# A change to a kernel

A Trainium2 kernel in raw Bass. Each change is traced through the code before it is run; then its result is given, and at the end why.

## The inputs

From the reference program:

~~~python
kernel_name = 'mk_hybrid_d1_jaxref_r8_c68f3c'
~~~

The reference program's inputs, by name, type and shape:

~~~text
L0_attn_a_x: float32 [4, 512, 128]
L0_attn_a_norm_w: float32 [2, 128]
L0_attn_a_in_proj_w: float32 [2, 512, 128]
L0_attn_a_conv_w: float32 [2, 256, 4]
L0_attn_a_conv_b: float32 [2, 256]
L0_attn_a_x_proj_w: float32 [2, 40, 256]
L0_attn_a_dt_w: float32 [2, 256, 8]
L0_attn_a_dt_b: float32 [2, 256]
L0_attn_a_A_log: float32 [2, 256, 16]
L0_attn_a_Dp: float32 [2, 256]
L0_attn_a_out_w: float32 [2, 128, 256]
L0_attn_b_Wq: float32 [128, 64]
L0_attn_b_Wk: float32 [128, 64]
L0_attn_b_Wg1: float32 [128, 16]
L0_attn_b_Wg2: float32 [16, 64]
L0_attn_b_Wv: float32 [128, 128]
L0_attn_b_Wg: float32 [128, 128]
L0_attn_b_bg: float32 [128]
L0_attn_b_Wo: float32 [128, 128]
L0_ffn_gate_w: float32 [8, 128]
L0_ffn_w1: float32 [8, 128, 512]
L0_ffn_b1: float32 [8, 512]
L0_ffn_w2: float32 [8, 512, 128]
L0_ffn_b2: float32 [8, 128]
~~~

## The kernel

This version passes the check below. Parts that the changes do not touch are left out, as marked.

~~~python
from contextlib import ExitStack
import numpy as np
import concourse.bass as bass
from concourse import mybir
P = 128
D = 128
B, SEQ = 4, 512
TOK = B * SEQ
NCH = 4
CH = TOK // NCH
LAYERS = 2
HALVES = 2
NST = 16
DTR = 8
KCONV = 4
BETA = 0.6
QTOK = 1024
SPAN = 64
UNITS = TOK // SPAN
UPB = SEQ // SPAN
GRP = 4
EXP, DFF, CAP = 8, 512, 320
SLOTS = EXP * CAP
NBLK = TOK // P
ST = SLOTS // P
GS = 4
NT = 3
FJ = DFF // P
HEADS, DK, DV = 16, 4, 8
GT = HEADS * DK * DV // P
EPS = 1e-5
FAR = 4096.0
# ... lines 33 to 35 left out
ALU = mybir.AluOpType
ACT = mybir.ActivationFunctionType
AX = mybir.AxisListType
SM = {}
# ... lines 40 to 45 left out
SMALL = _at
C_ID, C_AVG, C_AVG8, C_TRI, C_ONE, C_RAMP, C_EBASE, C_MASK, C_IOTA, C_CENTRE = range(10)
NCONST = 10
XW = 3 * 2 * NST + DTR
GQ, GK, GV, GG, GO, GG1, GEND = 0, 512, 1024, 1536, 1664, 1792, 1808
NORMS = [(True, None), (False, 0), (False, 1), (True, None), (True, None)]
def pieces(e):
    a = e * CAP
    out = []
    while a < (e + 1) * CAP:
        n = min(P - a % P, (e + 1) * CAP - a)
        out.append((a // P, a % P, n, a - e * CAP))
        a += n
    return out
def centred_before(k):
    return sum(c for c, _ in NORMS[:k])
def build(nc, io):
    with ExitStack() as ctx:
        def sb(name, shape, dt=F32):
            return ctx.enter_context(nc.sbuf_tensor(name, shape, dt))
        sems = {}
        def sem(name):
            if name not in sems:
                sems[name] = ctx.enter_context(nc.semaphore(name))
            return sems[name]
        X = sb("X", [P, TOK])
        F = sb("F", [P, 8 * TOK])
        BIG = sb("BIG", [P, 12 * TOK])
        STK = sb("STK", [P, TOK], BF16)
        SEL = sb("SEL", [P, NST, P], BF16)
        AUX = sb("AUX", [P, TOK])
        WIN = sb("WIN", [P, LAYERS, 4 * P])
        XPW = sb("XPW", [P, LAYERS, HALVES, XW])
        DTW = sb("DTW", [P, LAYERS, HALVES * P])
        WOUT = sb("WOUT", [P, LAYERS, HALVES, P])
        SMT = sb("SMT", [P, SMALL])
        CST = sb("CST", [P, NCONST, P])
        NEGA = sb("NEGA", [P, LAYERS * HALVES, NST])
        RTS = sb("RTS", [P, 9, NBLK])
        IDX = sb("IDX", [P, ST], U32)
        A0 = sb("A0", [P, HALVES * NST * (UNITS + 1)])
        PS = ctx.enter_context(nc.psum_tensor("PS", [P, 8, CH], F32))
        ident = CST[:, C_ID, :]
        avg_all = CST[:, C_AVG, :]
        W1 = BIG[:, 0:2 * TOK].rearrange("p (e f) -> p e f", e=EXP)
        W2 = BIG[:, 2 * TOK:4 * TOK].rearrange("p (e j d) -> p e j d", e=EXP, j=FJ)
        RT = AUX[:, 0:10 * P].rearrange("p (i d) -> p i d", d=P)
        def tile(k):
            return BIG[:, (4 + k) * TOK:(5 + k) * TOK]
        XN = tile(7)
        def small(name, k=0):
            return SMT[:, SM[name] + k:SM[name] + k + 1]
        def ch(ap, c):
            return ap[:, c * CH:(c + 1) * CH]
        def flat(ap):
            return ap.rearrange("p a b -> p (a b)")
        xs = F[:, 0:2 * TOK].rearrange("p (m t) -> p m t", m=HALVES)
        zs = F[:, 2 * TOK:4 * TOK].rearrange("p (m t) -> p m t", m=HALVES)
        delta = F[:, 4 * TOK:6 * TOK].rearrange("p (m t) -> p m t", m=HALVES)
        u = F[:, 6 * TOK:8 * TOK].rearrange("p (m t) -> p m t", m=HALVES)
        Y = u
        def slot(par, k):
            return BIG[:, (9 * par + k) * 1024:(9 * par + k + 1) * 1024].rearrange("p (m t) -> p m t", m=HALVES)
        def xpad(par):
            return BIG[:, (9 * par + 7) * 1024:(9 * par + 7) * 1024 + HALVES * (SEQ + 3)].rearrange(
                "p (m t) -> p m t", m=HALVES)
        def split_rest(par):
            return slot(par, 6)[0:96, 0, :]
        def split_mid(par):
            return slot(par, 5)[0:96, 0, :].bitcast(BF16)[:, 0:CH]
        def rank(par):
            return slot(par, 6)[:, 1, :]
        dec = [BIG[:, g * 8192:(g + 1) * 8192].rearrange("p (m j n t) -> p m j n t", m=HALVES, j=GRP, n=NST) for g in (0, 1)]
        state = BIG[:, 16384:18432].rearrange("p (m n t) -> p m n t", m=HALVES, n=NST)
        prod = [BIG[:, 18432 + k * 2048:20480 + k * 2048].rearrange("p (m n t) -> p m n t", m=HALVES, n=NST) for k in (0, 1)]
        rbm = [BIG[0:SPAN + NST, 22528 + k * 1024:23552 + k * 1024] for k in (0, 1)]
        ut = [AUX[0:SPAN + NST, k * 256:(k + 1) * 256] for k in (0, 1)]
        us = [AUX[:, 512 + k * 128:640 + k * 128].rearrange("p (m t) -> p m t", m=HALVES) for k in (0, 1)]
        bt = AUX[0:SPAN, 768:768 + UNITS * NST].rearrange("p (i n) -> p i n", n=NST)
        carry = AUX[:, 1280:1312].rearrange("p (m n) -> p m n", m=HALVES)
        zero_w = AUX[0:SPAN + NST, 1312:1328]
        one_e = BIG[:, 9216:13312].rearrange("p (m t) -> p m t", m=HALVES)
        above = BIG[:, 18432:22528].rearrange("p (m t) -> p m t", m=HALVES)
        a0 = A0[:, :].rearrange("p (m n i) -> p m n i", m=HALVES, n=NST)
        rows_in = F[:, 0:SLOTS].rearrange("p (k d) -> p k d", d=P)
        rows_out = F[:, 3072:3072 + SLOTS].rearrange("p (k d) -> p k d", d=P)
        xdisp = F[:, 6144:6144 + SLOTS]
        hid = [F[:, 8704 + k * FJ * CAP:8704 + (k + 1) * FJ * CAP].rearrange("p (j s) -> p j s", j=FJ) for k in (0, 1)]
        xtok = F[:, 11264:11264 + TOK].rearrange("p (k d) -> p k d", d=P)
        fetched = F[:, 13312:13312 + TOK].rearrange("p (k d) -> p k d", d=P)
        diag = tile(3).rearrange("p (k d) -> p k d", d=P)
        row_hot = tile(0)[:, 0:TOK // 2].bitcast(BF16).rearrange("p (k d) -> p k d", d=P)
        passed = RT[:, 0:3, :].rearrange("p a b -> p (a b)")[:, 0:NBLK * (ST + 1)].rearrange("p (b h) -> p b h", h=ST + 1)
        tile_hot = RT[:, 3:6, :].rearrange("p a b -> p (a b)")[:, 0:NBLK * ST].bitcast(BF16).rearrange(
            "p (b i h) -> p b i h", i=2, h=ST)
# ... lines 141 to 144 left out
        GC = F[:, 8192:8192 + 2 * GT * P + HEADS * DK]
        GW = F[:, 9472:9472 + GEND]
        RED = GC[:, 0:GT * P].rearrange("p (g m) -> p g m", g=GT)
        SPR = GC[:, GT * P:2 * GT * P].rearrange("p (g m) -> p g m", g=GT)
        WG2 = GC[:, 2 * GT * P:2 * GT * P + HEADS * DK]
        token_dram = [nc.dram_tensor(f"tokens{k}", (TOK, D), F32, kind="Internal").ap() for k in (0, 1)]
        result_dram = [nc.dram_tensor(f"results{k}", (TOK, D), F32, kind="Internal").ap() for k in (0, 1)]
        def norm_input(k, c):
            if k == 0:
                return [(sem("x_loaded"), 16)]
            if k == 1:
                return [(sem("norm_out"), c + 1)]
            if k == 2:
                return [(sem("outproj_added"), c + 1)]
            if k == 3:
                return [(sem("moe_added"), c + 1)]
            return [(sem("o_copied"), c // 2 + 1)]
        def norm_buffers(k):
            src = tile(6) if k == 4 else X[:, :]
            dst = X[:, :] if k == 0 else (tile(6) if k == 4 else XN[:, :])
            t = {1: 4, 2: 0}.get(k, 3)
            return src, dst, tile(t), tile(t + 1), tile(t + 2)
        def norm_pe(pe, k):
            src, _, _, sq, _ = norm_buffers(k)
            avg = CST[:, C_AVG8, :] if k == 4 else avg_all
            if NORMS[k][0]:
                for c in range(NCH):
                    for s, v in norm_input(k, c):
                        pe.wait_ge(s, v)
                    pe.matmul(PS[:, c, :], avg, ch(src, c), start=True, stop=True).then_inc(sem("mean_ps"), 1)
            for c in range(NCH):
                pe.wait_ge(sem("squared"), NCH * k + c + 1)
                pe.matmul(PS[:, 4 + c, :], avg, ch(sq, c), start=True, stop=True).then_inc(sem("var_ps"), 1)
# ... lines 178 to 209 left out
        def rows_until(k, h):
            return NT * EXP * k + sum(1 for e in range(EXP) for tl, _, _, _ in pieces(e) if tl <= h)
        def norm_done(k, c=NCH - 1):
            return NCH * k + c + 1
        eps_tile = sb("EPSC", [P, 2])
        eps_col = eps_tile[:, 0:1]
        block = ctx.enter_context(nc.Block())
        @block.sync
        def _(sp):
# ... lines 219 to 221 left out
            sp.dma_start(WIN[:, :, :], io["w_in"]).then_inc(sem("mamba_loaded"), 16)
            sp.dma_start(XPW[:, :, :, :], io["w_x"]).then_inc(sem("mamba_loaded"), 16)
            sp.dma_start(DTW[96:96 + DTR + 1, :, :], io["w_dt"]).then_inc(sem("mamba_loaded"), 16)
            sp.dma_start(WOUT[:, :, :, :], io["w_out"]).then_inc(sem("mamba_loaded"), 16)
# ... lines 226 to 240 left out
            for k in (0, 1):
                for c in range(NCH):
                    sp.wait_ge(sem("token_rows"), NBLK * k + 4 * (c + 1))
                    sp.dma_start(token_dram[k][c * CH:(c + 1) * CH, :].rearrange("(j p) d -> p j d", p=P),
                                 xtok[:, 4 * c:4 * c + 4, :]).then_inc(sem("tokens_stored"), 16)
                sp.wait_ge(sem("scattered"), 16 * ST * (k + 1))
# ... lines 247 to 253 left out
            for c in range(NCH):
                sp.wait_ge(sem("moe_added"), NCH + c + 1)
                sp.dma_start(io["out"][:, c * CH:(c + 1) * CH], ch(X[:, :], c)).then_inc(sem("out_stored"), 16)
            sp.wait_ge(sem("tokens_stored"), 16 * NCH * 2)
            sp.wait_ge(sem("results_zeroed"), 32)
# ... lines 259 to 261 left out
        def _(pool):
# ... lines 263 to 266 left out
            for L in range(LAYERS):
# ... lines 268 to 271 left out
                for par in (0, 1):
                    nc.gpsimd.memset(xpad(par)[:, :, 0:KCONV - 1], 0.0).then_inc(sem("pads_set"), 1)
                    pool.wait_ge(sem("pads_set"), 4 * L + 2 * par + 1)
                    nc.gpsimd.memset(rank(par)[96:P, :], 1.0).then_inc(sem("pads_set"), 1)
                    pool.wait_ge(sem("pads_set"), 4 * L + 2 * par + 2)
                if L == 0:
                    nc.gpsimd.memset(zero_w, 0.0).then_inc(sem("zero_set"), 1)
                def split(c):
                    q = NCH * L + c
                    pool.wait_ge(sem("split_rest"), q + 1)
                    rest, mid = split_rest(c % 2), split_mid(c % 2)
                    part = slice(c * CH, (c + 1) * CH)
                    nc.gpsimd.tensor_copy(mid, rest).then_inc(sem("split_mid"), 1)
                    pool.wait_ge(sem("split_mid"), q + 1)
                    nc.gpsimd.tensor_copy(STK[32:64, part], mid[32:64, :]).then_inc(sem("split_done"), 1)
                    pool.wait_ge(sem("split_done"), 2 * q + 1)
                    nc.gpsimd.tensor_tensor(STK[64:96, part], rest[64:96, :], mid[64:96, :], ALU.subtract).then_inc(sem("split_done"), 1)
                    pool.wait_ge(sem("split_done"), 2 * q + 2)
                def sp_rest(c):
                    part = slice(c * CH, (c + 1) * CH)
                    pool.wait_ge(sem("sp_low"), NCH * L + c + 1)
                    pool.wait_ge(sem("sp_max"), NCH * L + c + 1)
                    nc.gpsimd.tensor_tensor(above[:, :, part], above[:, :, part], delta[:, :, part], ALU.subtract).then_inc(sem("sp_rest"), 1)
                for c in range(NCH - 1):
# ... lines 296 to 301 left out
                def inputs_of(s, base):
                    if not (isinstance(base, int) and base + s < 2):
                        pool.wait_ge(sem("ut_ps"), U0 + base + s - 1)
                    at = (base + s) * SPAN
                    sl = slice(at, at + SPAN) if isinstance(at, int) else bass.ds(at, SPAN)
                    nc.gpsimd.tensor_tensor(us[s % 2], delta[:, :, sl], xs[:, :, sl], ALU.mult).then_inc(sem("us_ready"), 1)
                def rows_of_b(s, base):
                    if not (isinstance(base, int) and base + s < 2):
                        pool.wait_ge(sem("v1_ps"), U0 + base + s - 1)
                        pool.wait_ge(sem("ut_ps"), U0 + base + s)
                    row = bt[:, base + s, :] if isinstance(base, int) else bt[:, bass.ds(base + s, 1), :].rearrange("p a n -> p (a n)")
                    nc.gpsimd.tensor_tensor(rbm[s % 2][0:SPAN, :].rearrange("p (n t) -> p n t", n=NST),
                                            CST[0:SPAN, C_MASK, 0:SPAN].unsqueeze(1).to_broadcast([SPAN, NST, SPAN]),
                                            row.unsqueeze(2).to_broadcast([SPAN, NST, SPAN]),
                                            ALU.mult).then_inc(sem("rb_ready"), 1)
                def fold(s, base):
                    p = prod[s % 2]
                    pool.wait_ge(sem("readout"), U0 + base + s + 1)
                    for h in (8, 4):
                        nc.gpsimd.tensor_tensor(p[:, :, 0:h, :], p[:, :, 0:h, :], p[:, :, h:2 * h, :], ALU.add
                                                ).then_inc(sem("folded"), 1)
                        if h == 8:
                            pool.wait_ge(sem("folded"), 2 * (U0 + base + s) + 1)
                def pool_slot(s, base, more=True):
                    if more:
                        inputs_of(s + 2, base)
                        rows_of_b(s + 2, base)
                    if not (isinstance(base, int) and base + s == 0):
                        fold(s - 1, base)
# ... lines 331 to 339 left out
                with pool.Fori(0, B - 1) as b:
                    for s in range(2, UPB + 2):
                        pool_slot(s, UPB * b)
                for s in range(2, UPB):
                    pool_slot(s, UNITS - UPB, s + 2 < UPB)
                fold(UPB - 1, UNITS - UPB)
            for k in (0, 1):
                if k == 0:
# ... lines 348 to 367 left out
        def _(act):
            chain = [0]
            def link(ins):
                chain[0] += 1
                ins.then_inc(sem("act_chain"), 1)
                act.wait_ge(sem("act_chain"), chain[0])
# ... lines 374 to 378 left out
            for L in range(LAYERS):
                norm_act(act, 1 + L)
                act.wait_ge(sem("pads_set"), 4 * (L + 1))
                if L == 0:
                    act.wait_ge(sem("results_zeroed"), 32)
                    act.wait_ge(sem("sel_ready"), 1)
                def inner_out(c):
                    q = NCH * L + c
                    for m in range(HALVES):
                        act.wait_ge(sem("inner_ps"), HALVES * q + m + 1)
                        if c >= 2:
                            act.wait_ge(sem("conv_done"), q - 1)
                        nc.scalar.activation(xpad(c % 2)[:, m, KCONV - 1:], PS[:, m, :], ACT.Copy).then_inc(sem("xb_out"), 1)
                def gate_out(c):
                    for m in range(HALVES):
                        act.wait_ge(sem("z_ps"), HALVES * (NCH * L + c) + m + 1)
                        nc.scalar.activation(ch(zs[:, m, :], c), PS[:, HALVES + m, :], ACT.Silu).then_inc(sem("z_out"), 1)
                def conv_out(c):
                    act.wait_ge(sem("conv_done"), NCH * L + c + 1)
                    nc.scalar.activation(xs[:, :, c * CH:(c + 1) * CH], slot(c % 2, 0), ACT.Silu).then_inc(sem("xs_ready"), 1)
                def small_out(c):
                    q = NCH * L + c
                    act.wait_ge(sem("xproj_ps"), q + 1)
                    nc.scalar.activation(rank(c % 2)[96:96 + DTR, :], PS[96:96 + DTR, 4, :], ACT.Copy).then_inc(sem("rank_ready"), 1)
                    act.wait_ge(sem("bt_ps"), q + 1)
                    nc.scalar.activation(flat(bt[:, UPB * c:UPB * (c + 1), :]), PS[0:SPAN, 5, 0:UPB * NST], ACT.Copy
                                         ).then_inc(sem("bt_ready"), 1)
                def sp_abs(c):
                    act.wait_ge(sem("dt_ps"), NCH * L + c + 1)
                    nc.scalar.activation(delta[:, :, c * CH:(c + 1) * CH], PS[:, 6:8, :], ACT.Abs).then_inc(sem("sp_abs"), 1)
                def sp_max(c):
                    nc.scalar.activation(above[:, :, c * CH:(c + 1) * CH], PS[:, 6:8, :], ACT.Relu).then_inc(sem("sp_max"), 1)
                def sp_exp(c):
                    part = slice(c * CH, (c + 1) * CH)
                    act.wait_ge(sem("sp_abs"), NCH * L + c + 1)
                    nc.scalar.activation(delta[:, :, part], delta[:, :, part], ACT.Exp, scale=-1.0).then_inc(sem("sp_e"), 1)
                def skip_out(c):
                    act.wait_ge(sem("xs_ready"), NCH * L + c + 1)
                    for m in range(HALVES):
                        nc.scalar.activation(Y[:, m, c * CH:(c + 1) * CH], xs[:, m, c * CH:(c + 1) * CH], ACT.Copy,
                                             scale=small("dp", HALVES * L + m)).then_inc(sem("dx_ready"), 1)
                for c in range(NCH):
                    inner_out(c)
                    gate_out(c)
                    if c > 0:
                        small_out(c - 1)
                        sp_abs(c - 1)
                        sp_max(c - 1)
                        skip_out(c - 1)
                    conv_out(c)
                for c in range(NCH - 1):
                    sp_exp(c)
                small_out(NCH - 1)
                sp_abs(NCH - 1)
                sp_exp(NCH - 1)
                for c in range(NCH):
                    part = slice(c * CH, (c + 1) * CH)
                    act.wait_ge(sem("sp_u"), NCH * L + c + 1)
                    act.wait_ge(sem("sp_low"), NCH * L + c + 1)
                    nc.scalar.activation(one_e[:, :, part], one_e[:, :, part], ACT.Ln).then_inc(sem("sp_log"), 1)
                act.wait_ge(sem("dec_zeroed"), 2 * L + 1)
                act.wait_ge(sem("delta_ready"), NCH * L + 1)
                U0 = L * UNITS
                def decays(gpar, part, tok0):
                    for j in range(8):
                        m, n = divmod(8 * part + j, NST)
                        sl = slice(tok0, tok0 + GRP * SPAN) if isinstance(tok0, int) else bass.ds(tok0, GRP * SPAN)
                        ins = nc.scalar.activation(
                            dec[gpar][:, m, :, n, 1:SPAN],
                            delta[:, m, sl].rearrange("p (j t) -> p j t", j=GRP)[:, :, 1:SPAN],
                            ACT.Exp, scale=NEGA[:, HALVES * L + m, n:n + 1])
                    if part == GRP - 1:
                        ins.then_inc(sem("decays_ready"), 1)
                def act_slot(s, base, group=True, turned=True):
                    if turned:
                        act.wait_ge(sem("ut_ps"), U0 + base + s + 3)
                        act.wait_ge(sem("v1_ps"), U0 + base + s + 1)
                        nc.scalar.activation(ut[s % 2], PS[0:SPAN + NST, 6, 0:256], ACT.Copy).then_inc(sem("ut_out"), 1)
                    if group:
                        g = s // GRP + 1
                        if s % GRP == 0 and not (isinstance(base, int) and base + s < GRP):
                            act.wait_ge(sem("state1"), U0 + base + s)
                        decays(g % 2, s % GRP, base * SPAN + g * GRP * SPAN)
                for part in range(GRP):
                    decays(0, part, 0)
                    if part == 0:
                        sp_max(NCH - 1)
                        skip_out(NCH - 1)
                    if part < 2:
                        act.wait_ge(sem("ut_ps"), U0 + part + 1)
                        nc.scalar.activation(ut[part], PS[0:SPAN + NST, 6, 0:256], ACT.Copy).then_inc(sem("ut_out"), 1)
                    if part == 2:
                        act.wait_ge(sem("dec_zeroed"), 2 * L + 2)
                        act.wait_ge(sem("a0_arg"), L + 1)
                        nc.scalar.activation(a0[:, :, :, 0:UNITS], a0[:, :, :, 0:UNITS], ACT.Exp).then_inc(sem("a0_exp"), 1)
                act_slot(0, 0)
                act_slot(1, 0)
                with act.Fori(0, B - 1) as b:
                    for s in range(2, UPB + 2):
                        act_slot(s, UPB * b)
                for s in range(2, UPB):
                    act_slot(s, UNITS - UPB, s < GRP, s + 2 < UPB)
            def moe(k):
                for c in range(NCH):
                    act.wait_ge(sem("centred_ps"), NCH * k + c + 1)
                    nc.scalar.activation(ch(sq_moe, c), PS[:, c, :], ACT.Square).then_inc(sem("moe_squared"), 1)
                act.wait_ge(sem("token_var_ps"), k + 1)
                nc.scalar.activation(RTS[:, 8, :], PS[:, 1, 256:256 + NBLK], ACT.Sqrt, bias=eps_col).then_inc(sem("token_std"), 1)
                act.wait_ge(sem("token_rstd"), k + 1)
                for t in range(NBLK):
                    act.wait_ge(sem("rows_ps"), NCH * k + t // 4 + 1)
                    nc.scalar.activation(xtok[:, t, :], PS[:, 4 + t // 4, t % 4 * P:(t % 4 + 1) * P], ACT.Copy,
                                         scale=RTS[:, 8, t:t + 1]).then_inc(sem("token_rows"), 1)
                act.wait_ge(sem("shifted"), k + 1)
# ... lines 493 to 503 left out
            act.wait_ge(sem("rank16_ps"), 2)
            nc.scalar.activation(tile(5)[0:16, 0:QTOK], flat(PS[0:16, 0:2, :]), ACT.Copy).then_inc(sem("rank16"), 1)
            act.wait_ge(sem("kg_ps"), NCH)
            gates = tile(0)[:, 0:QTOK]
# ... lines 508 to 510 left out
            def copy_o(th):
                act.wait_ge(sem("o_part"), GT * (th + 1))
                nc.scalar.activation(tile(6)[:, th * QTOK:(th + 1) * QTOK], flat(PS[:, 6:8, :]), ACT.Copy
                                     ).then_inc(sem("o_copied"), 1)
            def copy_v(i):
                act.wait_ge(sem("v_ps"), i + 1)
                if i >= 2:
                    act.wait_ge(sem("kv_done"), i - 1)
                nc.scalar.activation(zs[:, 0, (i % 2) * QTOK:(i % 2 + 1) * QTOK], flat(PS[:, 2:4, :]), ACT.Copy
                                     ).then_inc(sem("v_out"), 1)
            copy_v(0)
# ... lines 522 to 524 left out
            for c in range(NCH):
                act.wait_ge(sem("gate_ps"), c + 1)
                nc.scalar.activation(ch(xs[:, 0, :], c), PS[:, 6 + c % 2, :], ACT.Silu, bias=small("bg")).then_inc(sem("gate_out"), 1)
            for i in range(2 * GT):
                if i >= 2:
# ... lines 530 to 536 left out
        def _(dve):
            chain = [0]
            def link(ins):
                chain[0] += 1
                ins.then_inc(sem("dve_chain"), 1)
                dve.wait_ge(sem("dve_chain"), chain[0])
# ... lines 543 to 546 left out
            for L in range(LAYERS):
                norm_dve(dve, 1 + L)
                def sp_low(c):
                    q = NCH * L + c
                    part = slice(c * CH, (c + 1) * CH)
                    dve.wait_ge(sem("sp_e"), q + 1)
                    nc.vector.tensor_scalar(one_e[:, :, part], delta[:, :, part], 1.0, None, ALU.add).then_inc(sem("sp_u"), 1)
                    dve.wait_ge(sem("sp_u"), q + 1)
                    nc.vector.scalar_tensor_tensor(out=delta[:, :, part], in0=one_e[:, :, part], scalar=-1.0, in1=delta[:, :, part],
                                                   op0=ALU.add, op1=ALU.subtract).then_inc(sem("sp_low"), 1)
                for c in range(NCH + 1):
# ... lines 558 to 565 left out
                    if c < NCH:
                        q = NCH * L + c
                        dve.wait_ge(sem("pads_set"), 4 * (L + 1))
                        if c >= 2:
                            dve.wait_ge(sem("xs_ready"), q - 1)
                        for j in range(KCONV):
                            for m in range(HALVES):
                                if j == 0:
                                    dve.wait_ge(sem("xb_out"), HALVES * q + m + 1)
                                tap = xpad(c % 2)[:, m, j:j + SEQ]
                                acc = slot(c % 2, 0)[:, m, :]
                                w = small("conv_w", KCONV * (HALVES * L + m) + j)
                                if j == 0:
                                    ins = nc.vector.tensor_scalar(acc, tap, w, small("conv_b", HALVES * L + m), ALU.mult, ALU.add)
                                else:
                                    ins = nc.vector.scalar_tensor_tensor(out=acc, in0=tap, scalar=w, in1=acc, op0=ALU.mult, op1=ALU.add)
                                if j < KCONV - 1:
                                    taps[0] += 1
                                    ins.then_inc(sem("taps"), 1)
                            if j < KCONV - 1:
                                dve.wait_ge(sem("taps"), taps[0])
                        ins.then_inc(sem("conv_done"), 1)
                    if c > 0:
                        q = NCH * L + c - 1
                        part = slice((c - 1) * CH, c * CH)
                        dve.wait_ge(sem("xproj_ps"), q + 1)
                        bc = PS[0:96, 4, :]
                        if c >= 3:
                            dve.wait_ge(sem("split_done"), 2 * (q - 1))
                        link(nc.vector.tensor_copy(STK[0:96, part], bc))
                        nc.vector.tensor_tensor(split_rest((c - 1) % 2), bc, STK[0:96, part], ALU.subtract).then_inc(sem("split_rest"), 1)
                sp_low(NCH - 1)
                for c in range(NCH):
                    q = NCH * L + c
                    part = slice(c * CH, (c + 1) * CH)
                    dve.wait_ge(sem("sp_log"), q + 1)
                    dve.wait_ge(sem("sp_rest"), q + 1)
                    nc.vector.tensor_tensor(delta[:, :, part], one_e[:, :, part], above[:, :, part], ALU.add).then_inc(sem("delta_ready"), 1)
                dve.wait_ge(sem("delta_ready"), NCH * (L + 1))
                nc.vector.memset(BIG[:, 8192:16384].rearrange("p (s t) -> p s t", t=SPAN)[:, :, 0:1], 0.0).then_inc(sem("dec_zeroed"), 1)
                for m in range(HALVES):
                    ins = nc.vector.tensor_tensor(
                        a0[:, m, :, 0:UNITS],
                        delta[:, m, :].rearrange("p (i t) -> p i t", t=SPAN)[:, :, 0].unsqueeze(1).to_broadcast([P, NST, UNITS]),
                        NEGA[:, HALVES * L + m, :].unsqueeze(2).to_broadcast([P, NST, UNITS]), ALU.mult)
                ins.then_inc(sem("a0_arg"), 1)
                dve.wait_ge(sem("a0_exp"), L + 1)
                nc.vector.memset(a0[:, :, :, 0:UNITS + 1:UPB], 0.0).then_inc(sem("a0_ready"), 1)
                dve.wait_ge(sem("a0_ready"), L + 1)
                U0 = L * UNITS
                def dve_slot(s, base, groups):
                    par = s % 2
                    if s % GRP == 0 or (isinstance(base, int) and base + s == 0):
                        dve.wait_ge(sem("decays_ready"), (U0 + s) // GRP + 1 + groups)
# ... lines 620 to 632 left out
                    if not (isinstance(base, int) and base + s < 2):
                        dve.wait_ge(sem("y_ps"), U0 + base + s - 1)
                    nc.vector.tensor_tensor(prod[par].rearrange("p m n t -> p m (n t)"), state.rearrange("p m n t -> p m (n t)"),
                                            flat(PS[:, 4:6, :]).unsqueeze(1).to_broadcast([P, HALVES, NST * SPAN]),
                                            ALU.mult).then_inc(sem("readout"), 1)
                    if not (isinstance(base, int) and base + s < 2):
                        gate(s - 2, base)
                def gate(s, base):
                    dve.wait_ge(sem("y_ps"), U0 + base + s + 1)
                    at = (base + s) * SPAN
                    sl = slice(at, at + SPAN) if isinstance(at, int) else bass.ds(at, SPAN)
                    nc.vector.tensor_tensor(Y[:, :, sl], PS[:, 7, 0:2 * SPAN].rearrange("p (m t) -> p m t", m=HALVES), zs[:, :, sl],
                                            ALU.mult).then_inc(sem("gated"), 1)
                dve_slot(0, 0, 0)
                dve_slot(1, 0, 0)
                with dve.Fori(0, B - 1) as b:
                    for s in range(2, UPB + 2):
                        dve_slot(s, UPB * b, UPB // GRP * b)
                for s in range(2, UPB):
                    dve_slot(s, UNITS - UPB, (UNITS - UPB) // GRP)
                def add_projected(c):
                    dve.wait_ge(sem("outproj_ps"), NCH * L + c + 1)
                    nc.vector.tensor_tensor(ch(X[:, :], c), ch(X[:, :], c), PS[:, c, :], ALU.add).then_inc(sem("outproj_added"), 1)
                add_projected(0)
                gate(UPB - 2, UNITS - UPB)
                add_projected(1)
                add_projected(2)
                gate(UPB - 1, UNITS - UPB)
                add_projected(3)
            dve.wait_ge(sem("x_again"), 16)
# ... lines 663 to 665 left out
            def by_block(ap):
                return ap.rearrange("p (b e) -> p b e", e=EXP)
            def over(ap):
                return ap.unsqueeze(2).to_broadcast([P, NBLK, EXP])
            def moe(k):
                for c in range(NCH):
                    dve.wait_ge(sem("moe_squared"), NCH * k + c + 1)
                    nc.vector.tensor_copy(ch(centred, c), PS[:, c, :]).then_inc(sem("moe_centred"), 1)
                R = [RT[:, i, :] for i in range(10)]
                S = [RTS[:, i, :] for i in range(8)]
# ... lines 676 to 725 left out
                for t in range(NBLK):
                    nc.vector.tensor_scalar(diag[:, t, :], ident, S[7][:, t:t + 1], None, ALU.mult).then_inc(sem("diagonals"), 1)
                def turned(g):
                    dve.wait_ge(sem("disp_ps"), ST // GS * k + g + 1)
                    nc.vector.tensor_copy(xdisp[:, g * CH:(g + 1) * CH], PS[:, g % 2, :]).then_inc(sem("dispatched"), 1)
                turned(0)
                turned(1)
# ... lines 733 to 739 left out
            def made(k, e):
                if k == 0 and e == 0:
                    dve.wait_ge(sem("b2_loaded"), 16)
                dve.wait_ge(sem("rows2_ps"), EXP * k + e + 1)
                for i, (h, a, n, _) in enumerate(pieces(e)):
                    nc.vector.tensor_tensor(rows_out[a:a + n, h, :], PS[a:a + n, 6 + e % 2, i * P:(i + 1) * P],
                                            B2R[a:a + n, e, :], ALU.add).then_inc(sem("rows_made"), 1)
# ... lines 747 to 775 left out
            for c in range(NCH):
                nc.vector.tensor_tensor(ch(xs[:, 1, :], c), ch(tile(6), c), ch(xs[:, 0, :], c), ALU.mult).then_inc(sem("o_gated"), 1)
            for c in range(NCH):
                dve.wait_ge(sem("attn_ps"), c + 1)
                nc.vector.tensor_tensor(ch(X[:, :], c), ch(X[:, :], c), PS[:, c, :], ALU.add).then_inc(sem("attn_added"), 1)
            moe(1)
        @block.tensor
        def _(pe):
            def mm(out, lhsT, rhs, start=True, stop=True):
                return nc.tensor.matmul(out, lhsT, rhs, start=start, stop=stop)
            pe.wait_ge(sem("consts_loaded"), 16)
            norm_pe(pe, 0)
            for L in range(LAYERS):
                norm_pe(pe, 1 + L)
                if L == 0:
                    pe.wait_ge(sem("mamba_loaded"), 64)
                def in_proj(c, part):
                    q = NCH * L + c
                    pe.wait_ge(sem("norm_out"), norm_done(1 + L, c))
                    for m in range(HALVES):
                        if c > 0:
                            pe.wait_ge(sem("z_out" if part else "xb_out"), HALVES * (q - 1) + m + 1)
                        k = HALVES * part + m
                        mm(PS[:, k, :], WIN[:, L, k * P:(k + 1) * P], ch(XN, c)).then_inc(sem("z_ps" if part else "inner_ps"), 1)
                def x_proj(c):
                    q = NCH * L + c
                    part = slice(c * CH, (c + 1) * CH)
                    pe.wait_ge(sem("xs_ready"), q + 1)
                    if c:
                        pe.wait_ge(sem("rank_ready"), q)
                        pe.wait_ge(sem("split_rest"), q)
                        pe.wait_ge(sem("bt_ready"), q)
                    for m in range(HALVES):
                        ins = mm(PS[0:XW, 4, :], XPW[:, L, m, :], xs[:, m, part], m == 0, m == HALVES - 1)
                    ins.then_inc(sem("xproj_ps"), 1)
                    for k in range(UPB):
                        at = c * CH + k * SPAN
                        for m in range(HALVES):
                            ins = mm(PS[0:SPAN, 5, k * NST:(k + 1) * NST], xs[:, m, at:at + SPAN], XPW[:, L, m, 0:NST],
                                     m == 0, m == HALVES - 1)
                    ins.then_inc(sem("bt_ps"), 1)
                def dt_proj(c):
                    q = NCH * L + c
                    pe.wait_ge(sem("rank_ready"), q + 1)
                    if c:
                        pe.wait_ge(sem("sp_abs"), q)
                        pe.wait_ge(sem("sp_max"), q)
                    for m in range(HALVES):
                        ins = mm(PS[:, 6 + m, :], DTW[96:96 + DTR + 1, L, m * P:(m + 1) * P], rank(c % 2)[96:96 + DTR + 1, :])
                    ins.then_inc(sem("dt_ps"), 1)
                in_proj(0, 0)
                in_proj(0, 1)
                for c in range(NCH):
                    if c + 1 < NCH:
                        in_proj(c + 1, 0)
                        in_proj(c + 1, 1)
                    x_proj(c)
                    dt_proj(c)
                pe.wait_ge(sem("split_done"), 2 * NCH * (L + 1))
                pe.wait_ge(sem("sel_ready"), 1)
                pe.wait_ge(sem("zero_set"), 1)
                pe.wait_ge(sem("sp_abs"), NCH * (L + 1))
                pe.wait_ge(sem("sp_max"), NCH * (L + 1))
                pe.wait_ge(sem("dx_ready"), HALVES * NCH * (L + 1))
                pe.wait_ge(sem("momentum_rows"), 32 * (L + 1))
                U0 = L * UNITS
                def turn(s, base):
                    par = s % 2
                    pe.wait_ge(sem("us_ready"), U0 + base + s + 1)
                    if not (isinstance(base, int) and base + s == 0):
                        pe.wait_ge(sem("ut_out"), U0 + base + s)
                    if s % UPB == 0:
                        mm(PS[SPAN:SPAN + NST, 6, 0:256], zero_w, flat(CST[0:SPAN + NST, 0:2, :]))
                    else:
                        pe.wait_ge(sem("rb_ready"), U0 + base + s)
                        mm(PS[SPAN:SPAN + NST, 6, 0:256], rbm[1 - par].rearrange("p (n t) -> p n t", n=NST)[:, :, SPAN - 1],
                           ut[1 - par])
                    for m in range(HALVES):
                        ins = nc.tensor.transpose(PS[0:SPAN, 6, m * P:(m + 1) * P], us[par][:, m, :], ident)
                    ins.then_inc(sem("ut_ps"), 1)
                def sum_y(s, base):
                    pe.wait_ge(sem("folded"), 2 * (U0 + base + s) + 2)
                    if not (isinstance(base, int) and base + s == 0):
                        pe.wait_ge(sem("gated"), U0 + base + s)
                    at = (base + s) * SPAN
                    sl = slice(at, at + SPAN) if isinstance(at, int) else bass.ds(at, SPAN)
                    mm(PS[:, 7, 0:2 * SPAN], ident, Y[:, :, sl], True, False)
                    for n in range(4):
                        ins = mm(PS[:, 7, 0:2 * SPAN], ident, prod[s % 2][:, :, n, :], False, n == 3)
                    ins.then_inc(sem("y_ps"), 1)
                def out_proj(c):
                    pe.wait_ge(sem("gated"), U0 + UPB * (c + 1))
                    for m in range(HALVES):
                        ins = mm(PS[:, c, :], WOUT[:, L, m, :], Y[:, m, c * CH:(c + 1) * CH], m == 0, m == HALVES - 1)
                    ins.then_inc(sem("outproj_ps"), 1)
                def pe_slot(s, base, turned=True):
                    par = s % 2
                    first = isinstance(base, int) and base + s == 0
                    pe.wait_ge(sem("ut_out"), U0 + base + s + 1)
                    pe.wait_ge(sem("rb_ready"), U0 + base + s + 1)
                    for m in range(HALVES):
                        if not first:
                            pe.wait_ge(sem(f"state{m}"), U0 + base + s)
                        for j in range(2):
                            nc.tensor.matmul(PS[:, 2 * m + j, :], ut[par][:, m * P:(m + 1) * P],
                                             rbm[par][:, j * CH:(j + 1) * CH], start=True, stop=False, skip_group_check=True)
                    pe.wait_ge(sem("carried"), U0 + L + base + s + 1)
                    for m in range(HALVES):
                        for j in range(2):
                            ins = nc.tensor.matmul(PS[:, 2 * m + j, :].rearrange("p (n t) -> p n t", t=SPAN)[:, :, 0], ident,
                                                   carry[:, m, 8 * j:8 * j + 8], start=False, stop=True, skip_group_check=True)
                        ins.then_inc(sem(f"v{m}_ps"), 1)
                    if not first:
                        pe.wait_ge(sem("readout"), U0 + base + s)
                    at = (base + s) * SPAN
                    sl = slice(at, at + SPAN) if isinstance(at, int) else bass.ds(at, SPAN)
                    for n in range(NST):
                        ins = mm(PS[:, 4 + n // 8, (n % 8) * SPAN:(n % 8 + 1) * SPAN], SEL[0:96, n, :], STK[0:96, sl])
                    ins.then_inc(sem("c_ps"), 1)
                    if not (isinstance(base, int) and base + s < 2):
# ... lines 896 to 902 left out
                with pe.Fori(0, B - 1) as b:
                    for s in range(2, UPB + 2):
                        pe_slot(s, UPB * b)
                for s in range(2, UPB):
                    pe_slot(s, UNITS - UPB, s + 2 < UPB)
                pe.wait_ge(sem("state1"), U0 + UNITS)
                out_proj(0)
                sum_y(UPB - 2, UNITS - UPB)
                out_proj(1)
                out_proj(2)
                sum_y(UPB - 1, UNITS - UPB)
                out_proj(3)
            def moe(k):
                for c in range(NCH):
                    pe.wait_ge(sem("stream_added" if k == 0 else "attn_added"), c + 1)
                    mm(PS[:, c, :], CST[:, C_CENTRE, :], ch(X[:, :], c)).then_inc(sem("centred_ps"), 1)
                pe.wait_ge(sem("moe_centred"), NCH * (k + 1))
                for t in range(NBLK):
                    ins = mm(PS[:, 1, 256 + t:257 + t], sq_moe[:, t * P:(t + 1) * P], CST[:, C_AVG, 0:1])
                ins.then_inc(sem("token_var_ps"), 1)
                for t in range(NBLK):
                    ins = mm(PS[:, 0, EXP * t:EXP * (t + 1)], centred[:, t * P:(t + 1) * P],
                             SMT[:, SM["gate"]:SM["gate"] + EXP])
                ins.then_inc(sem("logits_ps"), 1)
                for c in range(NCH):
                    for t in range(4):
                        ins = nc.tensor.transpose(PS[:, 4 + c, t * P:(t + 1) * P],
                                                  centred[:, (4 * c + t) * P:(4 * c + t + 1) * P], ident)
                    ins.then_inc(sem("rows_ps"), 1)
                pe.wait_ge(sem("chosen"), k + 1)
                mm(PS[:, 1, 0:P], CST[:, C_TRI, :], RT[:, 3, :])
                mm(PS[:, 2, 0:P], CST[:, C_ONE, :], RT[:, 3, :]).then_inc(sem("counts_ps"), 1)
                for t in range(NBLK):
                    pe.wait_ge(sem("row_hot"), NBLK * k + t + 1)
                    ins = mm(PS[:, 3, 0:2 * ST], row_hot[:, t, :], tile_hot[:, t].rearrange("p i h -> p (i h)"),
                             t == 0, t == NBLK - 1)
                ins.then_inc(sem("index_ps"), 1)
# ... lines 940 to 943 left out
                def turn_rows(g):
                    pe.wait_ge(sem(f"gathered{g}"), 16 * GS * (k + 1))
                    if g >= 2:
                        pe.wait_ge(sem("dispatched"), ST // GS * k + g - 1)
                    for i in range(GS):
                        ins = nc.tensor.transpose(PS[:, g % 2, i * P:(i + 1) * P], rows_in[:, GS * g + i, :], ident)
                    ins.then_inc(sem("disp_ps"), 1)
                def first_layer(e):
                    pe.wait_ge(sem("dispatched"), ST // GS * k + ((e + 1) * CAP + CH - 1) // CH)
                    for j in range(FJ):
                        if e:
                            pe.wait_ge(sem("hidden"), FJ * (EXP * k + e - 1) + j + 1)
                        mm(PS[:, 2 + j, 0:CAP], W1[:, e, j * P:(j + 1) * P], xdisp[:, e * CAP:(e + 1) * CAP]
                           ).then_inc(sem("hid_ps"), 1)
                def second_layer(e):
                    pe.wait_ge(sem("hidden"), FJ * (EXP * k + e + 1))
                    if e >= 2:
                        pe.wait_ge(sem("rows_made"), NT * (EXP * k + e - 1))
                    for i, (_, a, n, s0) in enumerate(pieces(e)):
                        for j in range(FJ):
                            ins = mm(PS[a:a + n, 6 + e % 2, i * P:(i + 1) * P], hid[e % 2][:, j, s0:s0 + n], W2[:, e, j, :],
                                     j == 0, j == FJ - 1)
                    ins.then_inc(sem("rows2_ps"), 1)
# ... lines 967 to 984 left out
            for c in range(NCH):
                pe.wait_ge(sem("norm_out"), norm_done(3, c))
                mm(PS[0:16, c, :], GW[:, GG1:GG1 + 16], ch(XN[:, :], c)).then_inc(sem("rank16_ps"), 1)
            pe.wait_ge(sem("norm_out"), norm_done(3))
            def gate(c):
                mm(PS[:, 6 + c % 2, :], GW[:, GG:GG + P], ch(XN[:, :], c)).then_inc(sem("gate_ps"), 1)
            gate(0)
            gate(1)
            pe.wait_ge(sem("rank16"), 2)
            kr = HEADS * DK
            for c in range(NCH):
                mm(PS[c // 2 * kr:(c // 2 + 1) * kr, 4 + c % 2, :], WG2[0:16, :], ch(tile(5)[0:16, :], c)).then_inc(sem("kg_ps"), 1)
            def part(i, bank, w0):
                th, g = divmod(i, GT)
                for j in range(2):
                    a = th * QTOK + j * CH
                    ins = mm(PS[:, bank + j, :], GW[:, w0 + g * P:w0 + (g + 1) * P], XN[:, a:a + CH])
                return ins
            def values(i):
                if i:
                    pe.wait_ge(sem("v_out"), i)
                part(i, 2, GV).then_inc(sem("v_ps"), 1)
            def keys(i):
                if i:
                    pe.wait_ge(sem("qs_done"), i)
                part(i, 0, GK).then_inc(sem("k_ps"), 1)
            def decay(i):
                th, g = divmod(i, GT)
                if i:
                    pe.wait_ge(sem("gla_state"), i)
                for j in range(2):
                    ins = mm(PS[:, 4 + j, :], SPR[th * kr:(th + 1) * kr, g, :],
                             tile(0)[th * kr:(th + 1) * kr, j * CH:(j + 1) * CH])
                ins.then_inc(sem("decay_ps"), 1)
            def read_out(i):
                th, g = divmod(i, GT)
                pe.wait_ge(sem("qs_done"), i + 1)
                if i == GT:
                    pe.wait_ge(sem("o_copied"), 1)
                for j in range(2):
                    ins = nc.tensor.matmul(PS[:, 6 + j, :], RED[:, g, :],
                                           tile(2)[:, (i % 2) * QTOK + j * CH:(i % 2) * QTOK + (j + 1) * CH],
                                           start=g == 0, stop=g == GT - 1)
                ins.then_inc(sem("o_part"), 1)
# ... lines 1029 to 1047 left out
            for c in range(NCH):
                pe.wait_ge(sem("o_gated"), c + 1)
                mm(PS[:, c, :], GW[:, GO:GO + P], ch(xs[:, 1, :], c)).then_inc(sem("attn_ps"), 1)
            moe(1)
_SHAPES = {
# ... lines 1053 to 1083 left out
def kernel(**inputs):
# ... lines 1085 to 1088 left out
    at = {k[len("L0_attn_b_"):]: v for k, v in a.items() if k.startswith("L0_attn_b_")}
    ff = {k[len("L0_ffn_"):]: v for k, v in a.items() if k.startswith("L0_ffn_")}
    consts, sel, momentum, red, spr = _constants()
    def halves(v):
        v = v.reshape(LAYERS, HALVES, P, -1)
        return v.transpose(2, 0, 1, 3).reshape(P, -1)
# ... lines 1095 to 1123 left out
    for name, shape in _SHAPES.items():
        host[f"in_{name}"] = np.ascontiguousarray(arrays[name])
        assert host[f"in_{name}"].shape == shape, (name, host[f"in_{name}"].shape, shape)
        io[name] = nc.dram_tensor(f"in_{name}", shape, F32, kind="ExternalInput").ap()
    io["out"] = nc.dram_tensor("out_x", (P, TOK), F32, kind="ExternalOutput").ap()
# ... lines 1129 to 1132 left out
~~~

## The check

Each version is built for the chip and then run in the instruction-level simulator with its race detector on. The run must end, and the outputs must be finite and agree with the reference within bounds. A version can fail by a data race, a semaphore race, a deadlock, NaN or inf, wrong values, a read of memory that it has not written, or a refusal by the build. The simulator fills memory that was never written with NaN and refuses most reads of bytes that still belong to an earlier tile.

## Change 1, to the kernel above

~~~diff
--- before.py
+++ after.py
@@ -113,6 +113,8 @@
             return slot(par, 6)[0:96, 0, :]
         def split_mid(par):
             return slot(par, 5)[0:96, 0, :].bitcast(BF16)[:, 0:CH]
+        def b_rows(par):
+            return slot(par, 5)[0:NST, 1, :]
         def rank(par):
             return slot(par, 6)[:, 1, :]
         dec = [BIG[:, g * 8192:(g + 1) * 8192].rearrange("p (m j n t) -> p m j n t", m=HALVES, j=GRP, n=NST) for g in (0, 1)]
@@ -400,6 +402,9 @@
                     q = NCH * L + c
                     act.wait_ge(sem("xproj_ps"), q + 1)
                     nc.scalar.activation(rank(c % 2)[96:96 + DTR, :], PS[96:96 + DTR, 4, :], ACT.Copy).then_inc(sem("rank_ready"), 1)
+                    nc.scalar.activation(b_rows(c % 2), PS[0:NST, 4, :], ACT.Copy).then_inc(sem("b_rows"), 1)
+                def bt_out(c):
+                    q = NCH * L + c
                     act.wait_ge(sem("bt_ps"), q + 1)
                     nc.scalar.activation(flat(bt[:, UPB * c:UPB * (c + 1), :]), PS[0:SPAN, 5, 0:UPB * NST], ACT.Copy
                                          ).then_inc(sem("bt_ready"), 1)
@@ -424,6 +429,7 @@
                         small_out(c - 1)
                         sp_abs(c - 1)
                         sp_max(c - 1)
+                        bt_out(c - 1)
                         skip_out(c - 1)
                     conv_out(c)
                 for c in range(NCH - 1):
@@ -431,11 +437,14 @@
                 small_out(NCH - 1)
                 sp_abs(NCH - 1)
                 sp_exp(NCH - 1)
+                bt_out(NCH - 1)
                 for c in range(NCH):
                     part = slice(c * CH, (c + 1) * CH)
                     act.wait_ge(sem("sp_u"), NCH * L + c + 1)
                     act.wait_ge(sem("sp_low"), NCH * L + c + 1)
                     nc.scalar.activation(one_e[:, :, part], one_e[:, :, part], ACT.Ln).then_inc(sem("sp_log"), 1)
+                    if c == 0:
+                        sp_max(NCH - 1)
                 act.wait_ge(sem("dec_zeroed"), 2 * L + 1)
                 act.wait_ge(sem("delta_ready"), NCH * L + 1)
                 U0 = L * UNITS
@@ -462,7 +471,6 @@
                 for part in range(GRP):
                     decays(0, part, 0)
                     if part == 0:
-                        sp_max(NCH - 1)
                         skip_out(NCH - 1)
                     if part < 2:
                         act.wait_ge(sem("ut_ps"), U0 + part + 1)
@@ -588,7 +596,7 @@
                     if c > 0:
                         q = NCH * L + c - 1
                         part = slice((c - 1) * CH, c * CH)
-                        dve.wait_ge(sem("xproj_ps"), q + 1)
+                        dve.wait_ge(sem("b_rows"), q + 1)
                         bc = PS[0:96, 4, :]
                         if c >= 3:
                             dve.wait_ge(sem("split_done"), 2 * (q - 1))
@@ -808,12 +816,6 @@
                     for m in range(HALVES):
                         ins = mm(PS[0:XW, 4, :], XPW[:, L, m, :], xs[:, m, part], m == 0, m == HALVES - 1)
                     ins.then_inc(sem("xproj_ps"), 1)
-                    for k in range(UPB):
-                        at = c * CH + k * SPAN
-                        for m in range(HALVES):
-                            ins = mm(PS[0:SPAN, 5, k * NST:(k + 1) * NST], xs[:, m, at:at + SPAN], XPW[:, L, m, 0:NST],
-                                     m == 0, m == HALVES - 1)
-                    ins.then_inc(sem("bt_ps"), 1)
                 def dt_proj(c):
                     q = NCH * L + c
                     pe.wait_ge(sem("rank_ready"), q + 1)
@@ -823,6 +825,11 @@
                     for m in range(HALVES):
                         ins = mm(PS[:, 6 + m, :], DTW[96:96 + DTR + 1, L, m * P:(m + 1) * P], rank(c % 2)[96:96 + DTR + 1, :])
                     ins.then_inc(sem("dt_ps"), 1)
+                    pe.wait_ge(sem("b_rows"), q + 1)
+                    for k in range(UPB):
+                        ins = nc.tensor.transpose(PS[0:SPAN, 5, k * NST:(k + 1) * NST], b_rows(c % 2)[:, k * SPAN:(k + 1) * SPAN],
+                                                  ident[0:NST, 0:NST])
+                    ins.then_inc(sem("bt_ps"), 1)
                 in_proj(0, 0)
                 in_proj(0, 1)
                 for c in range(NCH):
~~~

### Trace

**Step 1. Hunks in order.**
- `b_rows(par)` is new: slot 5, half 1, partitions 0:16, 512 fp32.
- `small_out` gains a ScalarE copy of PS[0:16, 4, :] into `b_rows`, incrementing new semaphore `b_rows`. The bank 5 copy becomes `bt_out`.
- `bt_out(c - 1)` runs after `sp_max(c - 1)` in the loop, and `bt_out(3)` after `sp_exp(3)`.
- `sp_max(3)` moves from after `decays(0, 0, 0)` to after the first Ln.
- The DVE split waits on `b_rows` instead of `xproj_ps`.
- `x_proj` loses 16 small matmuls into bank 5. `dt_proj` gains a wait on `b_rows` and eight transposes into bank 5, with `bt_ps`.

**Step 2. Where does `b_rows` lie?** `slot(par, 5)` starts at (9·par+5)·1024. Half 1 is columns 5632:6144 for par 0 and 14848:15360 for par 1. `split_mid` takes half 0, 512 bf16, so words 5120:5376 or 14336:14592. `rank` and `split_rest` are in slot 6. `xpad` is 7168:8198 and 16384:17414. `one_e` is 9216:13312 and `above` 18432:22528. Norm k=1 uses tiles 4 to 6, 16384:22528; k=2 uses tiles 0 to 2, 8192:14336. The only overlaps are with `dec[0]` (0:8192) and `dec[1]` (8192:16384).

**Step 3. Are the values the same?** The removed matmul computed xsᵀ @ `XPW[:, L, m, 0:NST]`, summed over m. Rows 0:16 of PS bank 4 hold the same product untransposed, since its stationary operand is all XW=104 columns. Transposing 64 tokens at a time gives [64, 16] at columns k·16 of bank 5, the layout `bt_out` reads. The data stays fp32.

**Step 4. Is the transpose legal?** Input is [16, 64] at partition 0, identity `ident[0:NST, 0:NST]` is [16, 16] at partition 0, and output is [64, 16] in PSUM at partition 0. Contraction size 16 matches. Eight of them fill 128 fp32 columns of one bank. Per the Trainium skill's PSUM page, `first_mm` clears bits and not data, so successive complete transposes in one bank keep each other's data. All 16 input partitions are written by the copy.

**Step 5. Bank 4 readers.** ScalarE reads quadrant 0 of bank 4 for `b_rows`, and DVE reads PS[0:96, 4]. Do they collide? DVE now has `dve.wait_ge(sem("b_rows"), q + 1)`, and that increment follows the copy's completion, so they are apart. The rank copy reads quadrant 3, which DVE does not touch. `b_rows` itself follows `xproj_ps`, so dropping that DVE wait loses nothing. The next `x_proj` waits `split_rest` at q, which follows `b_rows` at q transitively. That orders the bank 4 overwrite behind the new read.

**Step 6. Reuse of `b_rows`.** At c=2 ScalarE rewrites par 0, last read by the transposes of c=0. `bt_out(0)` ran in iteration 1 behind `act.wait_ge(sem("bt_ps"), q + 1)`, before `small_out(2)` in iteration 3. At c=3, `bt_out(1)` ran in iteration 2. For L=1, c=0 writes after `bt_out(2)` of L=0, and the `dec` readers finished before `outproj_added`, which feeds norm 2 and so `inner_ps`. Ordered.

**Step 7. Bank 5.** `dt_proj(c)` writes it after `x_proj(c)` on the PE, which waits `bt_ready` at q, the copy of c-1. For c=0 the previous owner is the norm variance of chunk 1; `in_proj(1)` has waited `norm_done(1 + L, 1)` before, as for the old writes. After the loop `pe_slot` writes banks 4 and 5. What orders `bt_out(3)` before that? PE waits `sp_max` at NCH·(L+1); `sp_max(3)` now sits after `bt_out(3)` and Ln(0) on ScalarE, whose queue the skill's PSUM page calls strict FIFO. PE also waits `dx_ready`, later still, so bank 5 is free by then.

**Step 8. Is there a cycle?** Trip c=0: PE does in_proj(0), in_proj(1), x_proj(0), then dt_proj(0) waiting for `rank_ready` 1 and `b_rows` 1. ScalarE iteration 1 does inner_out(1), gate_out(1), small_out(0) giving both, sp_abs(0) on `dt_ps` 1, sp_max(0), bt_out(0) on `bt_ps` 1, and conv_out(1). DVE conv(1) precedes its own wait on `b_rows` 1, so conv_out(1) can proceed. Middle trip c=2: dt_proj(2) needs `sp_abs` 2 and `sp_max` 2, issued in ScalarE iteration 2, then `b_rows` 3 from iteration 3. x_proj(2) needs `split_rest` 2, DVE iteration 2 after `b_rows` 2. Last: DVE at c=4 waits `b_rows` 4; ScalarE reaches small_out(3) after sp_exp(0..2), which need only `sp_abs`. PE x_proj(3) needs `split_rest` 3 from DVE iteration 3. Then sp_abs(3), sp_exp(3) and bt_out(3) need `dt_ps` and `bt_ps` 4, whose waits are met. All advance. L=1 adds 4 to each count.

**Step 9. Moved `sp_max(3)`.** Its input banks 6 and 7 are complete once sp_abs(3) waited `dt_ps`, and PE writes them next only after `sp_max` 4. It writes `above` columns 19968:20480 and 22016:22528, disjoint from `xpad`, and `prod` comes later. Ln(0) needs `sp_u` and `sp_low` of chunk 0, neither depending on `sp_max(3)`. `sp_rest(3)` still follows `sp_max` and `sp_low`. The move only makes it available earlier.

**Step 10. Do the `dec` writers overrun `b_rows`?** The `decays` writes come from ScalarE after every `bt_out`, each of which waited `bt_ps`. The DVE memset of 8192:16384 waits `delta_ready` 4, which needs `sp_log` 4, later on ScalarE than `bt_out(3)`. The first `dec_zeroed` increment, presumably over 0:8192, is in unseen lines. If it follows any `sp_e` of this layer or the last `xs_ready`, then `bt_out(2)` precedes it, because conv_out(3) and sp_exp(0) come after it on ScalarE. Its actual waits are left out and cannot be settled here.

**Step 11. Does Pool read `bt` early?** `bt` now appears after `sp_exp(3)` rather than before `sp_abs(3)`. Pool's wait for it is in left-out lines. `delta_ready`, `sp_log` and `sp_max(3)` all still follow `bt_out(3)`, so a wait on any of them, or on `bt_ready`, holds. The `bt_ready` count is still one per chunk.

**Step 12. Weighing.** No printed line yields a race, a cycle or a wrong value. The riskiest new access is the PE read of `b_rows`, in a region later overwritten by `dec`. It is closed by `act.wait_ge(sem("bt_ps"), q + 1)` in `bt_out` ahead of Ln and the decays. What remains is the unseen first zeroing of `dec[0]`, which would be a data race if it waited only on `dt_ps` or `sp_abs`. The forecast is a pass.

Verdict before the run: it passes the check (chance of passing: 82 in 100).

### Result

The version passed the check.

## Why change 1 passed

A near version failed with a data race:

~~~text
PsumBankConflict: PSUM bank conflict (core 0): DVE READ(PS) and the earlier Activation READ(PS) both use PSUM bank 4, partitions 0-31, and nothing orders them: the earlier instruction is Activation instruction #36 and engine DVE is only synchronized with Activation instructions through #32.
Prior Instruction I-1334 : ACT Activation out=[dt.float32@BIG_set+5632:[[24576, 16], [1, 512]]] in=[dt.float32@PS_set+2048:[[4096, 16], [1, 512]], 0, 1, 0] func=ActivationFunctionType.Copy  update:S[b_rows]++1
Current Instruction I-2411 : DVE TensorCopy wait:S[xproj_ps]>=1 out=[dt.bfloat16@STK_set:[[2048, 96], [1, 512]]] in=[dt.float32@PS_set+2048:[[4096, 96], [1, 512]]]  update:S[dve_chain]++1
~~~

From that version to this one:

~~~diff
--- before.py
+++ after.py
@@ -597,5 +597,5 @@
                         q = NCH * L + c - 1
                         part = slice((c - 1) * CH, c * CH)
-                        dve.wait_ge(sem("xproj_ps"), q + 1)
+                        dve.wait_ge(sem("b_rows"), q + 1)
                         bc = PS[0:96, 4, :]
                         if c >= 3:
~~~

The easiest place to break was PSUM bank 4. The change adds a ScalarE read of it, `nc.scalar.activation(b_rows(c % 2), PS[0:NST, 4, :], ACT.Copy)`, and DVE reads `PS[0:96, 4, :]` for the split. Both cover partitions 0 to 15, so both touch quadrant 0. The older ScalarE read, `PS[96:96 + DTR, 4, :]`, lies in quadrant 3 and needs no order against DVE. The Trainium skill's PSUM page states the rule: two engines may not be in one bank and quadrant together, two reads included.

The line that keeps it right is `dve.wait_ge(sem("b_rows"), q + 1)`, because the increment comes with the completion of the ScalarE copy. The near version kept `dve.wait_ge(sem("xproj_ps"), q + 1)`, which releases both readers at the same moment. Its message names exactly that pair: I-1334, the Activation copy updating `S[b_rows]`, and I-2411, the DVE TensorCopy waiting for `S[xproj_ps]>=1`, in bank 4, partitions 0-31, "nothing orders them".

Nothing is lost by the exchange, since ScalarE itself waited for `xproj_ps` at q + 1 before the copy. The next overwrite of bank 4 waits for `split_rest`, which now follows the copy as well.

The trace in hindsight. The forecast was right. Step 5 decided it: it paired the two bank 4 readers in quadrant 0, closed them with the `b_rows` wait, and noted that the rank copy sits in quadrant 3. The near version's message names that same pair.

One phrase of step 2 is false: "The only overlaps are with `dec[0]` (0:8192) and `dec[1]` (8192:16384)". `b_rows(1)` is 14848:15360, and `W1`, `W2` and `tile(k)` are also views of `BIG`: `W2` is 4096:8192, which covers 5632:6144, and `tile(3)` is 14336:16384, which covers 14848:15360.

Steps 10 and 11 rested on left-out lines: the first zeroing of `dec` and Pool's wait for `bt`. The pass settles both for the checker; on a chip, not run.

To carry over. When a change adds a second engine's read of a PSUM bank, list every reader by 32-partition quadrant, and check that a same-quadrant reader waits on the other's completion, not merely on the matmul that filled the bank.
